# A change to a kernel

A Trainium2 kernel in Tile for eight cores. Each change is traced through the code before it is run; then its result is given, and at the end why.

## The inputs

From the reference program:

~~~python
kernel_name = 'mk_conv_preact_d2_conv_nchw384_c98793'
~~~

The reference program's inputs, by name, type and shape, before any split over the cores:

~~~text
x: bfloat16 [2, 384, 128, 128]
L0_conv_w_qkv: bfloat16 [1152, 384]
L0_conv_w_dw: bfloat16 [1152, 1, 3, 3]
L0_conv_w_proj: bfloat16 [384, 384]
L0_conv_temperature: bfloat16 [8, 1, 1]
L0_conv_a1: bfloat16 [1]
L0_conv_a2: bfloat16 [1]
L0_conv_a3: bfloat16 [1]
L0_conv_a4: bfloat16 [1]
L1_conv_fft_filter: bfloat16 [384, 8, 5]
L1_conv_w_in: bfloat16 [384, 384]
L1_conv_w_dw: bfloat16 [384, 1, 3, 3]
L1_conv_w_out: bfloat16 [384, 192]
~~~

## The kernel

This version passes the check below. Parts that the changes do not touch are left out, as marked.

~~~python
import numpy as np
from concourse import mybir, bass
from concourse.libnrt import PhysicalAddress, get_dma_mask_from_physical, logical_to_physical_core_id
from concourse.kernels.custom_comms.operand import DstId, remote_transfer
BF = mybir.dt.bfloat16
F32 = mybir.dt.float32
AF = mybir.ActivationFunctionType
OP = mybir.AluOpType
AX = mybir.AxisListType
GROUPS = [list(range(8))]
def input_shard_spec():
    return {}
def _consts():
    c = np.arange(384)
    g = (c[:, None] // 12 == c[None, :] // 12).astype(np.float32)
    gm = g.reshape(3, 128, 384).transpose(1, 0, 2).copy()
    percore = np.zeros((8, 128, 4), np.float32)
    for r in range(8):
        percore[r, :, 0] = r // 4
        percore[r, :, 1] = 0.0 if r % 4 == 0 else 1.0
        percore[r, :, 2] = 0.0 if r % 4 == 3 else 1.0
    basis = []
# ... lines 23 to 48 left out
def kernel(tc, ins, outs):
# ... lines 50 to 52 left out
    V, S, G, PE = nc.vector, nc.scalar, nc.gpsimd, nc.tensor
# ... lines 54 to 59 left out
    s_d = nc.dram_tensor("s_d", [6, 255, 48], BF, kind="Internal")
    mt_d = nc.dram_tensor("mt_d", [2, 384, 384], BF, kind="Internal")
    F16 = mybir.dt.float16
    VM = 5
    PERM = [(0, 0, 128), (1, 192, 320), (2, 128, 192), (2, 320, 384)]
    import contextlib
    with contextlib.ExitStack() as es:
        P = es.enter_context(tc.sbuf_pool(name="P", bufs=1))
        es1 = es.enter_context(contextlib.ExitStack())
        PS = es1.enter_context(tc.tile_pool(name="PS", bufs=1, space=bass.MemoryType.PSUM))
        def mm():
            return PS.tile([128, 512], F32, name="mm", tag="mm", bufs=6)
        def mt(cols=1024):
            return PS.tile([128, 1024], BF, name="tr", tag="mm", bufs=6)
        def sm():
            return PS.tile([128, 512], F32, name="sm", tag="sm", bufs=1)
        bufA = P.tile([128, 13260], BF, name="bufA")
        bufB = P.tile([128, 13260], BF, name="bufB")
        bufV = P.tile([128, 12288], BF, name="bufV")
        bufY = P.tile([128, 24576], BF, name="bufY")
        ident = P.tile([128, 128], BF, name="ident")
        identf = P.tile([128, 128], F32, name="identf")
        gm = P.tile([128, 3, 384], BF, name="gm")
        pc = P.tile([128, 4], F32, name="pc")
        dg = P.tile([128, 27, 128], BF, name="dg")
        xo = bufA[:, 0:3 * 34 * 128].rearrange("p (k h w) -> p k h w", k=3, h=34)
        h0 = (pid % 4) * 32
        bi = pid // 4
        xrow = x[bass.ds(bi, 1), :, :, :].rearrange("b c h w -> (b c) h w").rearrange("(k p) h w -> p k h w", p=128)
        for k in range(3):
            nc.sync.dma_start(out=xo[:, k, 1:33, :], in_=xrow[:, k, bass.ds(h0, 32), :])
        wq = ins["L0_conv_w_qkv"]
        wdw = ins["L0_conv_w_dw"][:, :, :, :].rearrange("c o h w -> c (o h w)")
        wqkT = bufV[:, 5760:8064].rearrange("p (k c) -> p k c", k=3)
        wvT = bufV[:, 8064:9216].rearrange("p (k c) -> p k c", k=3)
        wpT = P.tile([48, 384], BF, name="wpT")
        wiT = P.tile([128, 3, 384], BF, name="wiT")
        woT = P.tile([128, 2, 384], BF, name="woT")
        dwv = P.tile([128, 3, 9], F32, name="dwv")
        dwl = P.tile([128, 3, 9], F32, name="dwl")
        f00 = P.tile([128, 3], F32, name="f00")
        wqk_r = bufV[0:96, 0:3072].rearrange("p (h c) -> p h c", h=8)
        wv_r = bufV[:, 3072:4224].rearrange("p (j c) -> p j c", j=3)
        dwv_r = P.tile([128, 3, 9], BF, name="dwv_r")
        V.memset(ident[:], 0.0)
        z = bufB[0:85, 0:864]
        V.memset(z, 0.0)
        G.affine_select(out=ident[:], in_=ident[:], pattern=[[-1, 128]], compare_op=OP.not_equal, fill=1.0, base=0, channel_multiplier=1)
        V.tensor_copy(out=identf[:], in_=ident[:])
# ... lines 109 to 117 left out
        with nc.allow_non_contiguous_dma(reason="tap scatter"):
            for t in range(3):
                for half in range(2):
                    src = wdw[bass.ds(pid * 48 + 384 * half, 48), :].rearrange("(q c) (d e) -> e q c d", q=3, e=3)[t]
                    nc.gpsimd.dma_start(out=s_d[3 * half:3 * half + 3, 126 + t, :].rearrange("q (c d) -> q c d", d=3), in_=src)
        def tp(srcs):
            t = mt()
            for (o, a, n, m) in srcs:
                PE.transpose(t[0:m, o:o + n], a, ident[0:n, 0:n])
            return t
        st1 = P.tile([128, 3, 2], F32, name="st1")
        bn = P.tile([128, 3, 5, 6], F32, name="bn")
        bno = P.tile([128, 3, 2], F32, name="bno")
        junk = bufV[:, 4224:5760]
        acc = P.tile([128, 3, 2], F32, name="acc")
# ... lines 133 to 139 left out
        sq1 = P.tile([128, 3], F32, name="sq1")
        V.tensor_tensor(out=sq1[:], in0=bno[:, :, 0], in1=bno[:, :, 0], op=OP.mult)
        V.tensor_tensor(out=bno[:, :, 1], in0=bno[:, :, 1], in1=sq1[:], op=OP.add)
        V.tensor_scalar(out=acc[:], in0=acc[:], scalar1=1.0 / 4096, scalar2=None, op0=OP.mult)
        V.scalar_tensor_tensor(out=st1[:], in0=bno[:], scalar=2560.0 / 4096, in1=acc[:], op0=OP.mult, op1=OP.add)
        warm = P.tile([128, 1], F32, name="warm")
        V.memset(warm[:], 1.0)
        S.activation(warm[:], warm[:], AF.Sqrt)
        def finish_stats(st, tag):
            sa = P.tile([128, 8, 6], F32, name="sa" + tag)
            with tc.collective(replica_groups=GROUPS, shared_outs=[sa[:]], sems=1) as cc:
                inc = cc.remote_dma_broadcast_einops(sa[:], st[:].rearrange("p a b -> p (a b)"), remote_sem=cc.sems[0], repeat="R p f -> S p R f")
                cc.wait_inc(cc.sems[0], inc, acquire=[sa[:]])
            ss = P.tile([128, 3, 2, 3], F32, name="ss" + tag)
            V.tensor_reduce(out=ss[:].rearrange("p k s b -> p b k s")[:, 0:2], in_=sa[:].rearrange("p (b q) (k s) -> p b k s q", b=2, k=3), axis=AX.X, op=OP.add)
            d = P.tile([128, 3, 2], F32, name="d" + tag)
            V.tensor_tensor(out=d[:], in0=ss[:, :, :, 1], in1=ss[:, :, :, 0], op=OP.subtract)
            V.scalar_tensor_tensor(out=ss[:, :, :, 2], in0=d[:], scalar=pc[:, 0:1], in1=ss[:, :, :, 0], op0=OP.mult, op1=OP.add)
            sp3 = P.tile([128, 3, 3, 6], BF, name="sp3" + tag)
            rem = P.tile([128, 3, 6], F32, name="rem" + tag)
            ssf = ss[:].rearrange("p k s b -> p k (s b)")
            V.tensor_copy(out=sp3[:, :, 0, :], in_=ssf)
            V.tensor_tensor(out=rem[:], in0=ssf, in1=sp3[:, :, 0, :], op=OP.subtract)
            V.tensor_copy(out=sp3[:, :, 1, :], in_=rem[:])
            V.tensor_tensor(out=sp3[:, :, 2, :], in0=rem[:], in1=sp3[:, :, 1, :], op=OP.subtract)
            q = sm()
            for k2 in range(3):
                ks = [k for k in range(3) if abs(k - k2) <= 1]
                for k in ks:
                    PE.matmul(q[:, k2 * 18:k2 * 18 + 18], lhsT=gm[:, k, k2 * 128:(k2 + 1) * 128], rhs=sp3[:, k].rearrange("p t s -> p (t s)"), start=(k == ks[0]), stop=(k == ks[-1]))
            mv = P.tile([128, 3, 2, 3], F32, name="mv" + tag)
            V.tensor_reduce(out=mv[:].rearrange("p k s b -> p k (s b)"), in_=q[:, 0:54].rearrange("p (k t s) -> p k s t", k=3, t=3), axis=AX.X, op=OP.add)
            V.tensor_scalar(out=mv[:], in0=mv[:], scalar1=1.0 / 48, scalar2=None, op0=OP.mult)
            r = P.tile([128, 3, 3], F32, name="r" + tag)
            V.tensor_tensor(out=r[:], in0=mv[:, :, 0, :], in1=mv[:, :, 0, :], op=OP.mult)
            V.tensor_tensor(out=r[:], in0=mv[:, :, 1, :], in1=r[:], op=OP.subtract)
            V.tensor_scalar(out=r[:], in0=r[:], scalar1=0.0, scalar2=1e-5, op0=OP.max, op1=OP.add)
            S.activation(r[:], r[:], AF.Sqrt)
            mf = P.tile([128, 3, 3], F32, name="mf" + tag)
            mh = P.tile([128, 3, 3, 2], BF, name="mh" + tag)
            V.tensor_scalar(out=mf[:], in0=mv[:, :, 0, :], scalar1=-1.0, scalar2=None, op0=OP.mult)
            V.tensor_copy(out=mh[:, :, :, 0], in_=mf[:])
            V.tensor_tensor(out=mh[:, :, :, 1], in0=mf[:], in1=mh[:, :, :, 0], op=OP.subtract)
            V.reciprocal(out=r[:], in_=r[:])
            return r, mh
        for k in range(3):
            t = tp([(h * 96, wqk_r[:, h, k * 128:(k + 1) * 128], 96, 128) for h in range(8)])
            V.tensor_copy(out=wqkT[:, k, :], in_=t[:, 0:768])
        for k in range(3):
            t = tp([(j * 128, wv_r[:, j, k * 128:(k + 1) * 128], 128, 128) for j in range(3)])
            S.activation(wvT[:, k, :], t[:, 0:384], AF.Copy)
        r1, mh1 = finish_stats(st1, "1")
        wqs = P.tile([128, 3, 768], F16, name="wqs")
        wvs = P.tile([128, 3, 384], F16, name="wvs")
        bq = P.tile([128, 768], F32, name="bq")
        bv = P.tile([128, 3], F32, name="bv")
        mB = P.tile([128, 3, 2, 128], BF, name="mB")
        def scale_w(dst, src, r):
            V.tensor_scalar(out=dst[:, 0, :], in0=src[:, 0, :], scalar1=r[:, 0, 2:3], scalar2=None, op0=OP.mult)
            S.activation(dst[:, 1, :], src[:, 1, :], AF.Copy, scale=r[:, 1, 2:3])
            V.tensor_scalar(out=dst[:, 2, :], in0=src[:, 2, :], scalar1=r[:, 2, 2:3], scalar2=None, op0=OP.mult)
        scale_w(wqs, wqkT, r1)
        V.tensor_copy(out=mB[:], in_=mh1[:, :, 2, :].unsqueeze(3).broadcast_to([128, 3, 2, 128]))
        for half in range(2):
            q = mm()
            for k in range(3):
                for i in range(2):
                    PE.matmul(q[:, 0:384], lhsT=mB[:, k, i, :], rhs=wqs[:, k, half * 384:half * 384 + 384], start=(k == 0 and i == 0), stop=(k == 2 and i == 1))
            S.activation(bq[:, half * 384:half * 384 + 384], q[:, 0:384], AF.Copy)
        scale_w(wvs, wvT, r1)
        one = P.tile([128, 1], F32, name="one")
        V.tensor_scalar(out=one[:], in0=r1[:, 0, 0:1], scalar1=0.0, scalar2=1.0, op0=OP.mult, op1=OP.add)
        def bias_cols(dst, ws, mh):
            q = sm()
            for j in range(3):
                for k in range(3):
                    PE.matmul(q[:, 2 * j:2 * j + 2], lhsT=ws[:, k, j * 128:(j + 1) * 128], rhs=mh[:, k, 2, :], start=(k == 0), stop=(k == 2))
            V.tensor_reduce(out=dst[:], in_=q[:, 0:6].rearrange("p (j s) -> p j s", s=2), axis=AX.X, op=OP.add)
        bias_cols(bv, wvs, mh1)
        ysh = bufY[:].rearrange("p (r q n) -> p r q n", r=8, q=4)
        with tc.sbuf_pool(name="X", bufs=1) as X, tc.collective(replica_groups=GROUPS, shared_outs=[ysh], sems=1) as cc:
            inc = 0
            for ck in range(4):
                snd = X.tile([128, 8, 8, 96], BF, name="snd", bufs=2)
                for row in range(8):
                    for half in range(2):
                        q = mm()
                        for k in range(3):
                            PE.matmul(q[:, 0:384], lhsT=xo[:, k, 1 + 8 * ck + row, :], rhs=wqs[:, k, half * 384:half * 384 + 384], start=(k == 0), stop=(k == 2))
                        V.tensor_tensor(out=snd[:, 4 * half:4 * half + 4, row, :], in0=q[:, 0:384].rearrange("p (r c) -> p r c", r=4), in1=bq[:, half * 384:half * 384 + 384].rearrange("p (r c) -> p r c", r=4), op=OP.add)
                inc += cc.remote_dma_broadcast_einops(ysh[:, :, ck, :], snd[:].rearrange("p s h c -> p s (h c)"), remote_sem=cc.sems[0], rearrange="R p S n -> S p R n")
            cc.wait_inc(cc.sems[0], inc, acquire=[ysh])
        yv = bufB[:].rearrange("p (k h w) -> p k h w", k=3, h=34)
        v = bufV[:].rearrange("p (k n) -> p k n", k=3)
        G.memset(yv[:, :, :, 0:1], 0.0)
        G.memset(yv[:, :, :, 129:130], 0.0)
        V.tensor_scalar(out=dwv[:], in0=dwv_r[:], scalar1=one[:], scalar2=None, op0=OP.mult)
        for j in range(3):
            for tt in range(9):
                G.tensor_scalar(out=dg[:, j * 9 + tt, :], in0=ident[:], scalar1=dwv[:, j, tt:tt + 1], scalar2=None, op0=OP.mult)
        def dwconv(q, src, j, ch, taps=range(9)):
            for tt in taps:
                dy, dx = tt // 3, tt % 3
                PE.matmul(q[:], lhsT=dg[:, j * 9 + tt, :], rhs=src[:, j, 4 * ch + dy:4 * ch + dy + 4, dx:dx + 128], start=(tt == taps[0]), stop=(tt == taps[-1]))
        def v_unit_pe(u):
            ch, j = u // 3, u % 3
            q = mm()
            dwconv(q, yv, j, ch)
            S.activation(v[:, j, ch * 512:(ch + 1) * 512], q[:], AF.Copy)
        def v_unit(u):
            ch, j = u // 3, u % 3
            q = mm()
            dwconv(q, yv, j, ch, range(9 - VM))
            prev = q[:].rearrange("p (h w) -> p h w", w=128)
            for tt in range(9 - VM, 9):
                dy, dx = tt // 3, tt % 3
                if tt == 8:
                    dst = v[:, j, ch * 512:(ch + 1) * 512].rearrange("p (h w) -> p h w", w=128)
                else:
                    da = P.tile([128, 4, 128], F32, name="da", bufs=3)
                    dst = da[:]
                V.scalar_tensor_tensor(out=dst, in0=yv[:, j, 4 * ch + dy:4 * ch + dy + 4, dx:dx + 128], scalar=dwv[:, j, tt:tt + 1], in1=prev, op0=OP.mult, op1=OP.add)
                prev = dst
        units = list(range(24))
        for g, (r0, n) in enumerate([(0, 2)] + [(2 + 4 * i, 4) for i in range(8)]):
            for j in range(3):
                q = mm()
                for k in range(3):
                    PE.matmul(q[:, 0:n * 128], lhsT=wvs[:, k, j * 128:(j + 1) * 128], rhs=xo[:, k, r0:r0 + n, :].rearrange("p h w -> p (h w)"), start=(k == 0), stop=(k == 2))
                S.activation(yv[:, j, r0:r0 + n, 1:129], q[:, 0:n * 128].rearrange("p (h w) -> p h w", w=128), AF.Identity, bias=bv[:, j:j + 1])
            if g == 0:
                G.tensor_scalar(out=yv[:, :, 0, :], in0=yv[:, :, 0, :], scalar1=pc[:, 1:2], scalar2=None, op0=OP.mult)
            if g == 8:
                G.tensor_scalar(out=yv[:, :, 33, :], in0=yv[:, :, 33, :], scalar1=pc[:, 2:3], scalar2=None, op0=OP.mult)
            if g >= 2:
                v_unit(units.pop(0))
        pb = P.tile([48, 2, 48], BF, name="pb")
        mth = P.tile([48, 2, 384], BF, name="mth")
        tmpr = P.tile([48, 1], BF, name="tmpr")
        temp = P.tile([48, 1], F32, name="temp")
        av_r = P.tile([48, 4], BF, name="av_r")
        av = P.tile([48, 4], F32, name="av")
        ones = P.tile([96, 96], F32, name="ones")
        G.memset(ones[:], 1.0)
        dftm = P.tile([128, 2, 128], BF, name="dftm")
        ftab = P.tile([128, 384], F32, name="ftab")
        with tc.sbuf_pool(name="W", bufs=1) as W, tc.sbuf_pool(name="Q", bufs=1) as Q:
            def t_load(qd):
                T = Q.tile([128, 128, 48], BF, name="T", bufs=2)
                sap = s_d[:, :, :]
                nc.sync.dma_start(out=T[:].rearrange("p a b -> p (a b)"), in_=bass.AP(sap.tensor, qd * 255 * 48, [[48, 128], [1, 128 * 48]]))
                return T
            yqs = [bufY[:, b * 12288:(b + 1) * 12288].rearrange("p (h c) -> p h c", c=96) for b in range(2)]
            Ts = [t_load(0), t_load(1)]
            wp_r = W.tile([128, 3, 48], BF, name="wp_r")
            wi_r = W.tile([128, 3, 384], BF, name="wi_r")
            wo_r = W.tile([128, 3, 192], BF, name="wo_r")
            fl_r = W.tile([128, 3, 40], BF, name="fl_r")
            dwl_r = W.tile([128, 3, 9], BF, name="dwl_r")
            dff = W.tile([128, 2, 128], F32, name="dff")
            sel = W.tile([40, 128], F32, name="sel")
            flT = W.tile([40, 384], F32, name="flT")
            fl = ins["L1_conv_fft_filter"][:, :, :].rearrange("c u v -> c (u v)")
            w1dw = ins["L1_conv_w_dw"][:, :, :, :].rearrange("c o h w -> c (o h w)")
            dq = nc.gpsimd
            dq.dma_start(out=wp_r[:], in_=ins["L0_conv_w_proj"][:, bass.ds(pid * 48, 48)].rearrange("(j p) c -> p j c", p=128))
            dq.dma_start(out=tmpr[:], in_=ins["L0_conv_temperature"][bass.ds(pid, 1), :, :].rearrange("a b c -> a (b c)").broadcast_to([48, 1]))
            for i in range(4):
                dq.dma_start(out=av_r[:, i:i + 1], in_=ins["L0_conv_a%d" % (i + 1)][:].unsqueeze(0).broadcast_to([48, 1]))
            for (j, lo, hi) in PERM:
                p0 = 64 if lo == 320 else 0
                n = hi - lo
                dq.dma_start(out=wi_r[p0:p0 + n, j, :], in_=ins["L1_conv_w_in"][lo:hi, :])
                dq.dma_start(out=fl_r[p0:p0 + n, j, :], in_=fl[lo:hi, :])
                dq.dma_start(out=dwl_r[p0:p0 + n, j, :], in_=w1dw[lo:hi, :])
            dq.dma_start(out=wo_r[:], in_=ins["L1_conv_w_out"][:, :].rearrange("(j p) c -> p j c", p=128))
# ... lines 316 to 318 left out
            for qd in range(6):
                T = Ts[qd]
                for b in range(2):
                    yq = yqs[b]
                    for c4 in range(4):
                        q = mm()
                        for cc_ in range(4):
                            c = c4 * 4 + cc_
                            cg = qd * 16 + c
                            o = cc_ * 128
                            PE.matmul(q[:, o:o + 128], lhsT=T[:, :, 3 * c + 1], rhs=yq[:, :, cg], start=True, stop=False)
                            PE.matmul(q[:, o + 1:o + 128], lhsT=T[:, :, 3 * c], rhs=yq[:, 0:127, cg], start=False, stop=False)
                            PE.matmul(q[:, o:o + 127], lhsT=T[:, :, 3 * c + 2], rhs=yq[:, 1:128, cg], start=False, stop=True)
                        S.activation(yq[:, :, qd * 16 + c4 * 4:qd * 16 + c4 * 4 + 4].rearrange("p h c -> p c h"), q[:].rearrange("p (c h) -> p c h", c=4), AF.Copy)
                        cnt += 1
                        if cnt % 4 == 2 and len(units) > 4:
                            v_unit(units.pop(0))
                if qd < 4:
                    Ts.append(t_load(qd + 2))
            V.tensor_copy(out=temp[:], in_=tmpr[:])
            V.tensor_copy(out=av[:], in_=av_r[:])
            t = tp([(j * 128, wp_r[:, j, :], 128, 48) for j in range(3)])
            V.tensor_copy(out=wpT[:], in_=t[0:48, 0:384])
            S.activation(warm[:], warm[:], AF.Exp)
            gs = P.tile([96, 2, 96], F32, name="gs")
            for b in range(2):
                gq = PS.tile([96, 96], F32, name="gq", tag="gq", bufs=1)
                for h in range(128):
                    PE.matmul(gq[:], lhsT=yqs[b][:, h, :], rhs=yqs[b][:, h, :], start=(h == 0), stop=(h == 127))
                V.tensor_copy(out=gs[:, b, :], in_=gq[:])
            xr = xo[:, :, 1:33, :]
            x1 = bufY[:, 0:12288].rearrange("p (k r a h w) -> p k r a h w", k=3, r=4, a=8, h=8)
            for pr in range(4):
                for k in range(3):
                    G.tensor_copy(out=x1[:, k, pr], in_=xr[:, k, 8 * pr:8 * pr + 8, :].rearrange("p h (a w) -> p a h w", a=8))
            id3 = identf[0:96, 0:96].unsqueeze(1).broadcast_to([96, 2, 96])
            dd = P.tile([96, 2, 96], F32, name="dd")
            n2 = P.tile([96, 2], F32, name="n2")
            V.tensor_tensor(out=dd[:], in0=gs[:], in1=id3, op=OP.mult)
            V.tensor_reduce(out=n2[:], in_=dd[:], axis=AX.X, op=OP.add)
            V.tensor_scalar(out=n2[:], in0=n2[:], scalar1=1e-24, scalar2=None, op0=OP.max)
            S.activation(n2[:], n2[:], AF.Sqrt)
# ... lines 361 to 364 left out
            at = P.tile([48, 2, 48], F32, name="at")
            wk = P.tile([48, 2, 48], F32, name="wk")
            top = P.tile([48, 2, 40], F32, name="top")
# ... lines 368 to 370 left out
            nm = P.tile([48, 2], F32, name="nm")
            ex = P.tile([48, 2, 48], F32, name="ex")
# ... lines 373 to 382 left out
            em = P.tile([48, 2, 4, 48], F32, name="em")
            sv = P.tile([48, 2, 4], F32, name="sv")
# ... lines 385 to 390 left out
            pa = P.tile([48, 2, 48], F32, name="pa")
# ... lines 392 to 398 left out
            with tc.collective(replica_groups=GROUPS, shared_outs=[mt_d.ap()], sems=1) as cc:
                inc = cc.remote_dma_broadcast_einops(mt_d.ap(), mth[:], remote_sem=cc.sems[0], repeat="R d b o -> S b (R d) o")
                cc.wait_inc(cc.sems[0], inc, acquire=[mt_d.ap()])
            while units:
                v_unit_pe(units.pop(0))
# ... lines 404 to 414 left out
            S.activation(flT[:], t[0:40, 0:384], AF.Copy)
            q = mm()
            PE.matmul(q[:, 0:384], lhsT=sel[:], rhs=flT[:], start=True, stop=True)
            S.activation(ftab[:], q[:, 0:384], AF.Copy)
            for j in range(3):
                for tt in range(9):
                    G.tensor_scalar(out=dg[:, j * 9 + tt, :], in0=ident[:], scalar1=dwl[:, j, tt:tt + 1], scalar2=None, op0=OP.mult)
        with tc.sbuf_pool(name="L", bufs=1) as L, contextlib.ExitStack() as es3:
            mts = P.tile([128, 3, 384], BF, name="mts")
            nc.sync.dma_start(out=mts[:], in_=mt_d[bass.ds(bi, 1), :, :].rearrange("b c o -> (b c) o").rearrange("(k p) o -> p k o", p=128))
            hg = L.tile([128, 8, 768], BF, name="hg")
            S.activation(warm[:], warm[:], AF.Sqrt)
            a1 = P.tile([128, 2, 3, 8], F32, name="a1")
            x1f = bufY[:, 0:12288].rearrange("p (k n) -> p k n", k=3)
            for ch in range(8):
                for j in range(3):
                    q = mm()
                    for k in range(3):
                        PE.matmul(q[:], lhsT=mts[:, k, j * 128:(j + 1) * 128], rhs=v[:, k, (ch // 2) * 1024:(ch // 2 + 1) * 1024].rearrange("p (h a w) -> p a h w", h=8, a=8)[:, 4 * (ch % 2):4 * (ch % 2) + 4], start=(k == 0), stop=(k == 2))
                    xs_ = x1f[:, j, ch * 512:(ch + 1) * 512]
                    V.scalar_tensor_tensor(out=xs_, in0=q[:], scalar=1.0, in1=xs_, op0=OP.mult, op1=OP.add, accum_out=a1[:, 0, j, ch:ch + 1])
                    jk = hg[:, (3 * ch + j) % 8, 0:512]
                    if ch > 2 and (ch * 3 + j) % 3 == 2:
                        V.scalar_tensor_tensor(out=jk, in0=xs_, scalar=1.0, in1=xs_, op0=OP.mult, op1=OP.mult, accum_out=a1[:, 1, j, ch:ch + 1])
                    else:
                        S.activation(jk, xs_, AF.Square, accum_out=a1[:, 1, j, ch:ch + 1])
            st2 = P.tile([128, 3, 2], F32, name="st2")
            V.tensor_reduce(out=st2[:].rearrange("p k s -> p s k"), in_=a1[:], axis=AX.X, op=OP.add)
            V.tensor_scalar(out=st2[:], in0=st2[:], scalar1=1.0 / 4096, scalar2=None, op0=OP.mult)
            r2, mh2 = finish_stats(st2, "2")
            S.activation(warm[:], warm[:], AF.Gelu)
            wis = P.tile([128, 3, 384], F16, name="wis")
            bi_ = P.tile([128, 3], F32, name="bi_")
            scale_w(wis, wiT, r2)
            bias_cols(bi_, wis, mh2)
            V.tensor_tensor(out=bi_[:], in0=bi_[:], in1=f00[:], op=OP.mult)
            f = bufB[:].rearrange("p (k h w) -> p k h w", k=3, h=34)
# ... lines 452 to 454 left out
            PL = es3.enter_context(tc.tile_pool(name="PL", bufs=1, space=bass.MemoryType.PSUM))
            def bank(tag):
                return PL.tile([128, 512], F32, name=tag, tag=tag, bufs=2)
            def front(prs):
                pairs = [(pr, a) for pr in prs for a in range(8)]
                tpxs, sps = {}, {}
                for tick in range(len(pairs) + 8):
                    if tick < len(pairs):
# ... lines 463 to 466 left out
                        tpx = L.tile([128, 384], BF, name="tpx", bufs=3)
# ... lines 468 to 470 left out
                    if 0 <= p < len(pairs):
                        q2 = bank("q2")
                        PE.matmul(q2[:, 0:384], lhsT=dftm[:, 0, :], rhs=tpxs.pop(p)[:], start=True, stop=True)
                        sp = L.tile([128, 384], BF, name="sp", bufs=8)
# ... lines 475 to 477 left out
                    if 0 <= h < len(pairs) // 4 and j < 3:
                        qf = bank("qf")
                        for a in range(4):
                            PE.matmul(qf[:, a * 128:(a + 1) * 128], lhsT=sps[4 * h + a][:, j * 128:(j + 1) * 128], rhs=dftm[:, 1, :], start=True, stop=True)
                        pr, half = pairs[4 * h][0], h % 2
                        dst = f[:, j, 1 + 8 * pr:9 + 8 * pr, 1 + 64 * half:65 + 64 * half].rearrange("p h (a w) -> p a h w", a=4)
                        src = qf[:].rearrange("p (a h w) -> p a h w", a=4, h=8)
                        if j % 2 == 0:
                            S.activation(dst, src, AF.Identity, bias=bi_[:, j:j + 1])
                        else:
                            V.tensor_scalar(out=dst, in0=src, scalar1=bi_[:, j:j + 1], scalar2=None, op0=OP.add)
                    yield
            hb = L.tile([128, 3, 2, 128], BF, name="hb")
            hv = hg[:].rearrange("p r (k s w) -> p r k s w", k=3, s=2)
            late = L.tile([128, 1], F32, name="late")
            pcl = L.tile([128, 2], F32, name="pcl")
            def halo_send():
                V.tensor_copy(out=hb[:, :, 0, :], in_=f[:, :, 1, 1:129])
                V.tensor_copy(out=hb[:, :, 1, :], in_=f[:, :, 32, 1:129])
                with tc.collective(replica_groups=GROUPS, shared_outs=[hg[:]], sems=1) as cc:
                    inc = cc.remote_dma_broadcast_einops(hg[:], hb[:].rearrange("p k r w -> p (k r w)"), remote_sem=cc.sems[0], repeat="R p f -> S p R f")
                    cc.wait_inc(cc.sems[0], inc, acquire=[hg[:]])
            def halo_take(after):
                V.tensor_scalar(out=late[:], in0=after, scalar1=1.0, scalar2=1.0, op0=OP.min, op1=OP.max)
                V.tensor_scalar(out=pcl[:], in0=pc[:, 1:3], scalar1=late[:], scalar2=None, op0=OP.mult)
                V.tensor_scalar(out=f[:, :, 0:1, 1:129], in0=hv[:, bass.ds((pid + 7) % 8, 1), :, 1, :].rearrange("p r k w -> p k r w"), scalar1=pcl[:, 0:1], scalar2=None, op0=OP.mult)
                V.tensor_scalar(out=f[:, :, 33:34, 1:129], in0=hv[:, bass.ds((pid + 1) % 8, 1), :, 0, :].rearrange("p r k w -> p k r w"), scalar1=pcl[:, 1:2], scalar2=None, op0=OP.mult)
            for _ in front([0, 1]):
                pass
            rbs = [t_.rearrange("p (r n) -> p r n", r=8) for t_ in (bufV[:], bufY[:, 12288:24576], bufA[:, 0:12288])]
            order = [1, 2, 3, 4, 5, 6, 0, 7]
            rest = front([2, 3])
            g0s, g1s, obs = {}, {}, {}
            def advance(k):
                for _ in range(k):
                    next(rest, None)
            def dwc(j, ch):
                q = bank("dw")
                dwconv(q, f, j, ch)
                return q
            def piece_out(n):
                ch = order[n]
                ob = L.tile([128, 3, 512], BF, name="ob", bufs=2)
                obs[n] = ob
                for j in range(3):
                    q = bank("dw")
                    PE.matmul(q[:], lhsT=woT[:, 0, j * 128:(j + 1) * 128], rhs=g0s[n][:], start=True, stop=False)
                    PE.matmul(q[:], lhsT=woT[0:64, 1, j * 128:(j + 1) * 128], rhs=g1s[n][:], start=False, stop=True)
                    V.tensor_tensor(out=ob[:, j, :].rearrange("p (h a w) -> p h a w", h=4, a=8), in0=q[:].rearrange("p (h a w) -> p h a w", h=4, a=8), in1=x1[:, j, ch // 2, :, 4 * (ch % 2):4 * (ch % 2) + 4, :].rearrange("p a h w -> p h a w"), op=OP.add)
                rb = rbs[n % 3]
                with tc.collective(replica_groups=GROUPS, shared_outs=[rb], sems=1, alternate_barrier_sems=True) as cc:
                    for arm in tc.SwitchCoreId([mybir.EngineType.Pool, mybir.EngineType.SP], n=128):
                        r = arm.logical % 8
                        tgt = logical_to_physical_core_id(arm.logical - r, 0, trn_type="TRN2")
                        def put(rr, src):
                            b_, hh = rr // 4, (rr % 4) * 32 + 4 * ch
                            nc.sync.dma_start(out=out[b_, :, hh:hh + 4, :].rearrange("(k p) h w -> p k (h w)", p=128), in_=src)
                        if r != 0:
                            pa_ = PhysicalAddress.from_phys(tgt)
                            mask = get_dma_mask_from_physical(arm.pa.phys, tgt)
                            cc.remote_dma_fused([remote_transfer(dst_ids=[DstId(rid=pa_.rid, pnc=pa_.pnc)], dma_engine_mask=mask, remote_sem=cc.sems[0].sem, src=obs[n][:].rearrange("p a b -> p (a b)"), dst=rb[:, r])])
                        else:
                            put(0, obs[n][:])
                            cc.wait_entry_barrier(synchronizes=[rb])
                            inc = sum(bin(get_dma_mask_from_physical(logical_to_physical_core_id(arm.logical + i, 0, trn_type="TRN2"), tgt)).count("1") for i in range(1, 8))
                            cc.wait_inc(cc.sems[0], inc, acquire=[rb])
                            for rr in range(1, 8):
                                put(rr, rb[:, rr].rearrange("p (k n) -> p k n", k=3))
            for n, ch in enumerate(order):
                if n == 6:
                    halo_take(g0s[4][:, 0:1])
                ge = L.tile([128, 512], BF, name="ge", bufs=2)
                ge1 = L.tile([64, 512], BF, name="ge1", bufs=2)
                g0s[n] = L.tile([128, 512], BF, name="g0", bufs=2)
                g1s[n] = L.tile([64, 512], BF, name="g1", bufs=2)
                qa = dwc(0, ch)
                S.activation(ge[:], qa[:], AF.Gelu)
                advance(8 if n == 1 else 0)
                if n > 0:
                    piece_out(n - 1)
                qb = dwc(1, ch)
                V.tensor_tensor(out=g0s[n][:], in0=qb[:], in1=ge[:], op=OP.mult)
                advance(8 if n == 1 else 0)
                qc = dwc(2, ch)
                S.activation(ge1[:], qc[0:64, :], AF.Gelu)
                V.tensor_tensor(out=g1s[n][:], in0=qc[64:128, :], in1=ge1[:], op=OP.mult)
                advance(8 if n == 1 else 0)
                if n == 1:
                    halo_send()
            piece_out(7)
~~~

## The check

Each version is built for the chip and then run in the instruction-level simulator with its race detector on. The run must end, and the outputs must be finite and agree with the reference within bounds. A version can fail by a data race, a semaphore race, a deadlock, NaN or inf, wrong values, a read of memory that it has not written, or a refusal by the build. The simulator fills memory that was never written with NaN and refuses most reads of bytes that still belong to an earlier tile. Tile gives a tile its slot at its first write; tiles of one tag take their slots in the order in which the code first writes them, while other ready work may be reordered; a deadlock over slots is found when the kernel is built.

## Change 1, to the kernel above

~~~diff
--- before.py
+++ after.py
@@ -60,7 +60,7 @@
     s_d = nc.dram_tensor("s_d", [6, 255, 48], BF, kind="Internal")
     mt_d = nc.dram_tensor("mt_d", [2, 384, 384], BF, kind="Internal")
     F16 = mybir.dt.float16
-    VM = 5
+    VP = 2
     PERM = [(0, 0, 128), (1, 192, 320), (2, 128, 192), (2, 320, 384)]
     import contextlib
     with contextlib.ExitStack() as es:
@@ -68,9 +68,9 @@
         es1 = es.enter_context(contextlib.ExitStack())
         PS = es1.enter_context(tc.tile_pool(name="PS", bufs=1, space=bass.MemoryType.PSUM))
         def mm():
-            return PS.tile([128, 512], F32, name="mm", tag="mm", bufs=6)
+            return PS.tile([128, 512], F32, name="mm", tag="mm", bufs=4)
         def mt(cols=1024):
-            return PS.tile([128, 1024], BF, name="tr", tag="mm", bufs=6)
+            return PS.tile([128, 1024], BF, name="tr", tag="mm", bufs=4)
         def sm():
             return PS.tile([128, 512], F32, name="sm", tag="sm", bufs=1)
         bufA = P.tile([128, 13260], BF, name="bufA")
@@ -181,54 +181,35 @@
             V.tensor_copy(out=mh[:, :, :, 0], in_=mf[:])
             V.tensor_tensor(out=mh[:, :, :, 1], in0=mf[:], in1=mh[:, :, :, 0], op=OP.subtract)
             V.reciprocal(out=r[:], in_=r[:])
-            return r, mh
+            return r, mh, mf
         for k in range(3):
             t = tp([(h * 96, wqk_r[:, h, k * 128:(k + 1) * 128], 96, 128) for h in range(8)])
             V.tensor_copy(out=wqkT[:, k, :], in_=t[:, 0:768])
         for k in range(3):
             t = tp([(j * 128, wv_r[:, j, k * 128:(k + 1) * 128], 128, 128) for j in range(3)])
             S.activation(wvT[:, k, :], t[:, 0:384], AF.Copy)
-        r1, mh1 = finish_stats(st1, "1")
-        wqs = P.tile([128, 3, 768], F16, name="wqs")
-        wvs = P.tile([128, 3, 384], F16, name="wvs")
-        bq = P.tile([128, 768], F32, name="bq")
-        bv = P.tile([128, 3], F32, name="bv")
-        mB = P.tile([128, 3, 2, 128], BF, name="mB")
+        r1, _, mf1 = finish_stats(st1, "1")
         def scale_w(dst, src, r):
             V.tensor_scalar(out=dst[:, 0, :], in0=src[:, 0, :], scalar1=r[:, 0, 2:3], scalar2=None, op0=OP.mult)
             S.activation(dst[:, 1, :], src[:, 1, :], AF.Copy, scale=r[:, 1, 2:3])
             V.tensor_scalar(out=dst[:, 2, :], in0=src[:, 2, :], scalar1=r[:, 2, 2:3], scalar2=None, op0=OP.mult)
-        scale_w(wqs, wqkT, r1)
-        V.tensor_copy(out=mB[:], in_=mh1[:, :, 2, :].unsqueeze(3).broadcast_to([128, 3, 2, 128]))
-        for half in range(2):
-            q = mm()
-            for k in range(3):
-                for i in range(2):
-                    PE.matmul(q[:, 0:384], lhsT=mB[:, k, i, :], rhs=wqs[:, k, half * 384:half * 384 + 384], start=(k == 0 and i == 0), stop=(k == 2 and i == 1))
-            S.activation(bq[:, half * 384:half * 384 + 384], q[:, 0:384], AF.Copy)
-        scale_w(wvs, wvT, r1)
-        one = P.tile([128, 1], F32, name="one")
-        V.tensor_scalar(out=one[:], in0=r1[:, 0, 0:1], scalar1=0.0, scalar2=1.0, op0=OP.mult, op1=OP.add)
         def bias_cols(dst, ws, mh):
             q = sm()
             for j in range(3):
                 for k in range(3):
                     PE.matmul(q[:, 2 * j:2 * j + 2], lhsT=ws[:, k, j * 128:(j + 1) * 128], rhs=mh[:, k, 2, :], start=(k == 0), stop=(k == 2))
             V.tensor_reduce(out=dst[:], in_=q[:, 0:6].rearrange("p (j s) -> p j s", s=2), axis=AX.X, op=OP.add)
-        bias_cols(bv, wvs, mh1)
-        ysh = bufY[:].rearrange("p (r q n) -> p r q n", r=8, q=4)
-        with tc.sbuf_pool(name="X", bufs=1) as X, tc.collective(replica_groups=GROUPS, shared_outs=[ysh], sems=1) as cc:
-            inc = 0
-            for ck in range(4):
-                snd = X.tile([128, 8, 8, 96], BF, name="snd", bufs=2)
-                for row in range(8):
-                    for half in range(2):
-                        q = mm()
-                        for k in range(3):
-                            PE.matmul(q[:, 0:384], lhsT=xo[:, k, 1 + 8 * ck + row, :], rhs=wqs[:, k, half * 384:half * 384 + 384], start=(k == 0), stop=(k == 2))
-                        V.tensor_tensor(out=snd[:, 4 * half:4 * half + 4, row, :], in0=q[:, 0:384].rearrange("p (r c) -> p r c", r=4), in1=bq[:, half * 384:half * 384 + 384].rearrange("p (r c) -> p r c", r=4), op=OP.add)
-                inc += cc.remote_dma_broadcast_einops(ysh[:, :, ck, :], snd[:].rearrange("p s h c -> p s (h c)"), remote_sem=cc.sems[0], rearrange="R p S n -> S p R n")
-            cc.wait_inc(cc.sems[0], inc, acquire=[ysh])
+        one = P.tile([128, 1], F32, name="one")
+        V.tensor_scalar(out=one[:], in0=r1[:, 0, 0:1], scalar1=0.0, scalar2=1.0, op0=OP.mult, op1=OP.add)
+        nmr = P.tile([128, 3], F32, name="nmr")
+        V.tensor_tensor(out=nmr[:], in0=mf1[:, :, 2], in1=r1[:, :, 2], op=OP.mult)
+        xn = xo.bitcast(F16)
+        for n, (ra, rb_) in enumerate([(1, 3), (3, 9), (0, 1), (9, 17), (17, 25), (25, 34)]):
+            for k in range(3):
+                if k == 1:
+                    S.activation(xn[:, k, ra:rb_, :], xo[:, k, ra:rb_, :], AF.Identity, scale=r1[:, k, 2:3], bias=nmr[:, k:k + 1])
+                else:
+                    (V if n < 2 or k == 0 else G).tensor_scalar(out=xn[:, k, ra:rb_, :], in0=xo[:, k, ra:rb_, :], scalar1=r1[:, k, 2:3], scalar2=nmr[:, k:k + 1], op0=OP.mult, op1=OP.add)
         yv = bufB[:].rearrange("p (k h w) -> p k h w", k=3, h=34)
         v = bufV[:].rearrange("p (k n) -> p k n", k=3)
         G.memset(yv[:, :, :, 0:1], 0.0)
@@ -248,10 +229,10 @@
             S.activation(v[:, j, ch * 512:(ch + 1) * 512], q[:], AF.Copy)
         def v_unit(u):
             ch, j = u // 3, u % 3
-            q = mm()
-            dwconv(q, yv, j, ch, range(9 - VM))
+            q = PS.tile([128, 512], F32, name="vu", tag="vu", bufs=2)
+            dwconv(q, yv, j, ch, range(VP))
             prev = q[:].rearrange("p (h w) -> p h w", w=128)
-            for tt in range(9 - VM, 9):
+            for tt in range(VP, 9):
                 dy, dx = tt // 3, tt % 3
                 if tt == 8:
                     dst = v[:, j, ch * 512:(ch + 1) * 512].rearrange("p (h w) -> p h w", w=128)
@@ -261,17 +242,51 @@
                 V.scalar_tensor_tensor(out=dst, in0=yv[:, j, 4 * ch + dy:4 * ch + dy + 4, dx:dx + 128], scalar=dwv[:, j, tt:tt + 1], in1=prev, op0=OP.mult, op1=OP.add)
                 prev = dst
         units = list(range(24))
-        for g, (r0, n) in enumerate([(0, 2)] + [(2 + 4 * i, 4) for i in range(8)]):
+        Ta = P.tile([128, 128, 48], BF, name="Ta")
+        def t_load(T, qd):
+            sap = s_d[:, :, :]
+            nc.sync.dma_start(out=T[:].rearrange("p a b -> p (a b)"), in_=bass.AP(sap.tensor, qd * 255 * 48, [[48, 128], [1, 128 * 48]]))
+            return T
+        t_load(Ta, 0)
+        vgroups = [(0, 2)] + [(2 + 4 * i, 4) for i in range(8)]
+        def v_in(g):
+            r0, n = vgroups[g]
             for j in range(3):
                 q = mm()
                 for k in range(3):
-                    PE.matmul(q[:, 0:n * 128], lhsT=wvs[:, k, j * 128:(j + 1) * 128], rhs=xo[:, k, r0:r0 + n, :].rearrange("p h w -> p (h w)"), start=(k == 0), stop=(k == 2))
-                S.activation(yv[:, j, r0:r0 + n, 1:129], q[:, 0:n * 128].rearrange("p (h w) -> p h w", w=128), AF.Identity, bias=bv[:, j:j + 1])
+                    PE.matmul(q[:, 0:n * 128], lhsT=wvT[:, k, j * 128:(j + 1) * 128], rhs=xn[:, k, r0:r0 + n, :].rearrange("p h w -> p (h w)"), start=(k == 0), stop=(k == 2))
+                S.activation(yv[:, j, r0:r0 + n, 1:129], q[:, 0:n * 128].rearrange("p (h w) -> p h w", w=128), AF.Copy)
             if g == 0:
                 G.tensor_scalar(out=yv[:, :, 0, :], in0=yv[:, :, 0, :], scalar1=pc[:, 1:2], scalar2=None, op0=OP.mult)
             if g == 8:
                 G.tensor_scalar(out=yv[:, :, 33, :], in0=yv[:, :, 33, :], scalar1=pc[:, 2:3], scalar2=None, op0=OP.mult)
-            if g >= 2:
+        ysh = bufY[:].rearrange("p (r q n) -> p r q n", r=8, q=4)
+        with tc.sbuf_pool(name="X", bufs=1) as X, tc.collective(replica_groups=GROUPS, shared_outs=[ysh], sems=1) as cc:
+            inc = 0
+            for ck in range(4):
+                snd = X.tile([128, 8, 8, 96], BF, name="snd", bufs=2)
+                for row in range(8):
+                    for half in range(2):
+                        q = mm()
+                        for k in range(3):
+                            PE.matmul(q[:, 0:384], lhsT=xn[:, k, 1 + 8 * ck + row, :], rhs=wqkT[:, k, half * 384:half * 384 + 384], start=(k == 0), stop=(k == 2))
+                        dst = snd[:, 4 * half:4 * half + 4, row, :]
+                        src = q[:, 0:384].rearrange("p (r c) -> p r c", r=4)
+                        if ck == 0 and half == 0 and row > 1:
+                            V.tensor_copy(out=dst, in_=src)
+                        else:
+                            S.activation(dst, src, AF.Copy)
+                    if ck > 0 and row == 2:
+                        v_in(2 + ck)
+                    if ck > 0 and row in (1, 5):
+                        v_unit(units.pop(0))
+                inc += cc.remote_dma_broadcast_einops(ysh[:, :, ck, :], snd[:].rearrange("p s h c -> p s (h c)"), remote_sem=cc.sems[0], rearrange="R p S n -> S p R n")
+                if ck == 0:
+                    for g in range(3):
+                        v_in(g)
+            cc.wait_inc(cc.sems[0], inc, acquire=[ysh])
+            for g in range(6, 9):
+                v_in(g)
                 v_unit(units.pop(0))
         pb = P.tile([48, 2, 48], BF, name="pb")
         mth = P.tile([48, 2, 384], BF, name="mth")
@@ -284,13 +299,9 @@
         dftm = P.tile([128, 2, 128], BF, name="dftm")
         ftab = P.tile([128, 384], F32, name="ftab")
         with tc.sbuf_pool(name="W", bufs=1) as W, tc.sbuf_pool(name="Q", bufs=1) as Q:
-            def t_load(qd):
-                T = Q.tile([128, 128, 48], BF, name="T", bufs=2)
-                sap = s_d[:, :, :]
-                nc.sync.dma_start(out=T[:].rearrange("p a b -> p (a b)"), in_=bass.AP(sap.tensor, qd * 255 * 48, [[48, 128], [1, 128 * 48]]))
-                return T
+            Tb = Q.tile([128, 128, 48], BF, name="Tb")
             yqs = [bufY[:, b * 12288:(b + 1) * 12288].rearrange("p (h c) -> p h c", c=96) for b in range(2)]
-            Ts = [t_load(0), t_load(1)]
+            Ts = [Ta, t_load(Tb, 1)]
             wp_r = W.tile([128, 3, 48], BF, name="wp_r")
             wi_r = W.tile([128, 3, 384], BF, name="wi_r")
             wo_r = W.tile([128, 3, 192], BF, name="wo_r")
@@ -301,7 +312,7 @@
             flT = W.tile([40, 384], F32, name="flT")
             fl = ins["L1_conv_fft_filter"][:, :, :].rearrange("c u v -> c (u v)")
             w1dw = ins["L1_conv_w_dw"][:, :, :, :].rearrange("c o h w -> c (o h w)")
-            dq = nc.gpsimd
+            dq = nc.sync
             dq.dma_start(out=wp_r[:], in_=ins["L0_conv_w_proj"][:, bass.ds(pid * 48, 48)].rearrange("(j p) c -> p j c", p=128))
             dq.dma_start(out=tmpr[:], in_=ins["L0_conv_temperature"][bass.ds(pid, 1), :, :].rearrange("a b c -> a (b c)").broadcast_to([48, 1]))
             for i in range(4):
@@ -331,10 +342,10 @@
                             PE.matmul(q[:, o:o + 127], lhsT=T[:, :, 3 * c + 2], rhs=yq[:, 1:128, cg], start=False, stop=True)
                         S.activation(yq[:, :, qd * 16 + c4 * 4:qd * 16 + c4 * 4 + 4].rearrange("p h c -> p c h"), q[:].rearrange("p (c h) -> p c h", c=4), AF.Copy)
                         cnt += 1
-                        if cnt % 4 == 2 and len(units) > 4:
+                        if cnt % 5 == 2 and len(units) > 5:
                             v_unit(units.pop(0))
                 if qd < 4:
-                    Ts.append(t_load(qd + 2))
+                    Ts.append(t_load(Ts[qd], qd + 2))
             V.tensor_copy(out=temp[:], in_=tmpr[:])
             V.tensor_copy(out=av[:], in_=av_r[:])
             t = tp([(j * 128, wp_r[:, j, :], 128, 48) for j in range(3)])
@@ -347,6 +358,8 @@
                     PE.matmul(gq[:], lhsT=yqs[b][:, h, :], rhs=yqs[b][:, h, :], start=(h == 0), stop=(h == 127))
                 V.tensor_copy(out=gs[:, b, :], in_=gq[:])
             xr = xo[:, :, 1:33, :]
+            for k in range(3):
+                nc.sync.dma_start(out=xr[:, k], in_=xrow[:, k, bass.ds(h0, 32), :])
             x1 = bufY[:, 0:12288].rearrange("p (k r a h w) -> p k r a h w", k=3, r=4, a=8, h=8)
             for pr in range(4):
                 for k in range(3):
@@ -441,9 +454,9 @@
             st2 = P.tile([128, 3, 2], F32, name="st2")
             V.tensor_reduce(out=st2[:].rearrange("p k s -> p s k"), in_=a1[:], axis=AX.X, op=OP.add)
             V.tensor_scalar(out=st2[:], in0=st2[:], scalar1=1.0 / 4096, scalar2=None, op0=OP.mult)
-            r2, mh2 = finish_stats(st2, "2")
+            r2, mh2, _ = finish_stats(st2, "2")
             S.activation(warm[:], warm[:], AF.Gelu)
-            wis = P.tile([128, 3, 384], F16, name="wis")
+            wis = P.tile([128, 3, 384], BF, name="wis")
             bi_ = P.tile([128, 3], F32, name="bi_")
             scale_w(wis, wiT, r2)
             bias_cols(bi_, wis, mh2)
@@ -552,16 +565,16 @@
                 g1s[n] = L.tile([64, 512], BF, name="g1", bufs=2)
                 qa = dwc(0, ch)
                 S.activation(ge[:], qa[:], AF.Gelu)
-                advance(8 if n == 1 else 0)
+                advance((0, 5, 3)[n] if n < 3 else 0)
                 if n > 0:
                     piece_out(n - 1)
                 qb = dwc(1, ch)
                 V.tensor_tensor(out=g0s[n][:], in0=qb[:], in1=ge[:], op=OP.mult)
-                advance(8 if n == 1 else 0)
+                advance((0, 5, 3)[n] if n < 3 else 0)
                 qc = dwc(2, ch)
                 S.activation(ge1[:], qc[0:64, :], AF.Gelu)
                 V.tensor_tensor(out=g1s[n][:], in0=qc[64:128, :], in1=ge1[:], op=OP.mult)
-                advance(8 if n == 1 else 0)
-                if n == 1:
+                advance((0, 5, 3)[n] if n < 3 else 0)
+                if n == 2:
                     halo_send()
             piece_out(7)
~~~

### Trace

1. Hunks in order.
- `VM = 5` becomes `VP = 2`.
- Tag `mm` (also used by `mt`) goes from 6 to 4 bufs.
- `finish_stats` also returns `mf`.
- `wqs`, `wvs`, `bq`, `bv`, `mB` go. `nmr` and `xn = xo.bitcast(F16)` arrive, with x normalised in place in bufA.
- `v_unit` takes a new PSUM tag `vu`, bufs 2, with 2 PE taps and 7 V taps.
- `Ta` goes into pool P, `t_load` takes a tile, and `v_in(g)` is split out. The q/k send loop now interleaves `v_in` and `v_unit`, and reads `wqkT` and `wvT`.
- Pool Q holds one `Tb`; `Ts` alternates Ta and Tb.
- `dq` becomes `nc.sync`.
- The unit cadence in the correlation loop becomes `cnt % 5`, `> 5`.
- x is reloaded into `xr`.
- `wis` becomes BF.
- `advance` is spread over n = 1 and 2, and `halo_send` moves to n = 2.

2. PSUM banks. Tags: mm 4 + sm 1 + vu 2 + gq 1 = 8 banks of 2 KiB, and the Trainium skill's PSUM page gives 8 per partition. A `v_unit` holds a vu bank until its first `scalar_tensor_tensor` reads `prev`. That read needs only PE results and a `da` slot (3 bufs, each consumed by the next tap). No circular wait over slots appears.

3. In-place normalisation. `xn` overlays `xo` byte for byte, both 2-byte types. The six row ranges (1,3), (3,9), (0,1), (9,17), (17,25), (25,34) cover rows 0..33 once each. Each op reads and writes identical addresses, so no element is read after being replaced. k=1 goes to S with pointer scale and bias, k=0 to V, k=2 to V or G; all operands are SBUF, legal for each. `nmr = mf1[..2] * r1[..2]` is -mean times 1/std, since `V.reciprocal(out=r[:], ...)` precedes the return. The algebra holds.

4. Mixed operand types: BF `wvT` against F16 `xn` in one matmul. Before the change, BF `xo` met F16 `wqs`, so the mix itself is one the builder takes. The bias columns with `wis` in BF meet `mh` in BF, a uniform pair.

5. Who owns the bytes of `wqkT` and `wvT` now? They are views: `wqkT = bufV[:, 5760:8064]` and `wvT = bufV[:, 8064:9216]`, rows of 768 and 384 per k. Before the change `scale_w(wqs, wqkT, r1)` and `scale_w(wvs, wvT, r1)` copied them into separate tiles before any `v` write. Those copies are removed, so the views must survive to the last q/k matmul and the last `v_in`.

6. Writes to the same buffer: `v = bufV[:].rearrange("p (k n) -> p k n", k=3)`, n = 4096. At tt = 8, `v_unit(u)` writes columns j*4096 + ch*512 onward, 512 wide.
- u=0: 0..511. u=1: 4096..4607.
- u=2 (ch 0, j 2): 8192..8703.
- u=3: 512..1023. u=4: 4608..5119.
- u=5 (ch 1, j 2): 8704..9215.
- u=6: 1024..1535. u=7: 5120..5631. u=8: 9216..9727.

For `wqkT` the first intruder is u=10 (ch 3, j 1), 5632..6143, which is popped in the correlation loop after all q/k matmuls, so `wqkT` survives.

7. For `wvT`: k=0 is 8064..8447, k=1 is 8448..8831, k=2 is 8832..9215. Unit 2 covers 256 of the 384 columns of k=0 and 256 of k=1; unit 5 covers the remainder of k=1 and all of k=2. When are they traced? `if ck > 0 and row in (1, 5): v_unit(units.pop(0))`:
- ck=1: row 1 → u0, row 2 → `v_in(3)`, row 5 → u1.
- ck=2: row 1 → u2, row 2 → `v_in(4)`, row 5 → u3.
- ck=3: row 1 → u4, row 2 → `v_in(5)`, row 5 → u5.
- Then g = 6, 7, 8, each `v_in` followed by u6, u7, u8.

So `v_in(4)` reads `lhsT=wvT[:, k, j * 128:(j + 1) * 128]` after unit 2 wrote over it. For k=0, columns 128..383 (j = 1 and 2) hold convolution output; for k=1, columns 0..255 (j = 0 and 1) do. Every j is hit. `v_in(6)` to `v_in(8)` find almost all of `wvT` replaced.

8. Could ordering rescue it? Tile tracks accesses on bufV and makes the later read wait on the earlier write, so the read faithfully returns the v values. It is ordered, hence no race, and the bytes are written, hence no NaN fill. Group 4 feeds yv rows 14..17, and groups 5..8 rows 18..33. About the lower 20 of the 34 rows of v input are wrong but finite.

9. SBUF space, since Ta (12288) replaces 11532 bytes of removed tiles. P, with each tile rounded to 32 bytes: big buffers 126784, constants through dg 10016, weights 4960, small statistics 544, two `finish_stats` sets 1664, `one` and `nmr` 64, Ta 12288, da 6144, pb..ftab 4288, gs/dd/n2 1568, at..pa 3456, mts..bi_ 4864: 176640. Pool L adds hg 12288, tpx 2304, sp 6144, hb 1536, late and pcl 64, ob 6144, and ge, ge1, g0, g1 8192: 36672. Sum 213312 against about 208 KiB. Without the rounding, about 840 bytes less, it fits at about 212470. Whether P reserves every tile for its whole life is not printed, and some tiles may lie in omitted lines. A refusal for space is therefore possible but not established.

10. T tiles. `Ts = [Ta, Tb]`; at qd=0 `t_load(Ts[0], 2)` refills Ta after its matmuls, at qd=3 `Ts[3]` = Tb takes 5. Sequence Ta, Tb, Ta, Tb, Ta, Tb; each refill is a tracked write after reads. Closed.

11. `dq = nc.sync`. The Trainium skill's DMA page ties casts to GpSimd. `xo`, a BF tile, was already loaded from `x` on sync, and `tmpr` BF is later copied to F32 `temp`, which fits bf16 inputs. No cast is visible.

12. x reload. `nc.sync.dma_start(out=xr[:, k], ...)` restores rows 1..32 before `G.tensor_copy(out=x1...)`; xn's readers precede it. The residual is unnormalised x again, as needed.

13. Front split. n=1 advances 15 ticks and n=2 advances 9, 24 in total, which matches 16 pairs + 8. At n=2, ch=3 reads f rows 12..17, and row 17 is pr=2's first. Whether tick 15 has finished pr=2 depends on the omitted lag lines; a lag of 8 would end its second half exactly at tick 14. `halo_send` follows the 24th tick, and `halo_take` comes at n=6. No printed line breaks it.

14. Weighing. The overwrite of `wvT` by units 2 and 5 before `v_in(4)` to `v_in(8)` follows from printed column ranges and holds on every schedule. The space total straddles the limit by an unprinted rule and is the lesser risk, though it would come first. The forecast is a build that runs to its end with finite, wrong outputs.

Verdict before the run: it gives wrong values (chance of passing: 5 in 100).

### Result

The version was refused by the build.

~~~text
ValueError: Not enough space for pool "L" with 35.8125 kb per partition, max_allocated=0 in MemoryType.SB. There was 35.34375 kb per partition left
Pool allocated at kernel.py:484
~~~

## Trying a fix

Step 9 applies: pool "L" needs 35.8125 kb, 35.34375 kb is left; Ta's 12288 bytes displaced 11532. Dropping one of three 2048-byte `da` buffers suffices: each tap reads only its predecessor. Steps 5 to 8 found the hidden `wvT` fault, so `wvT` moves to columns unit 11 first overwrites.

~~~diff
--- before.py
+++ after.py
@@ -92,5 +92,5 @@
         wdw = ins["L0_conv_w_dw"][:, :, :, :].rearrange("c o h w -> c (o h w)")
         wqkT = bufV[:, 5760:8064].rearrange("p (k c) -> p k c", k=3)
-        wvT = bufV[:, 8064:9216].rearrange("p (k c) -> p k c", k=3)
+        wvT = bufV[:, 9728:10880].rearrange("p (k c) -> p k c", k=3)
         wpT = P.tile([48, 384], BF, name="wpT")
         wiT = P.tile([128, 3, 384], BF, name="wiT")
@@ -238,5 +238,5 @@
                     dst = v[:, j, ch * 512:(ch + 1) * 512].rearrange("p (h w) -> p h w", w=128)
                 else:
-                    da = P.tile([128, 4, 128], F32, name="da", bufs=3)
+                    da = P.tile([128, 4, 128], F32, name="da", bufs=2)
                     dst = da[:]
                 V.scalar_tensor_tensor(out=dst, in0=yv[:, j, 4 * ch + dy:4 * ch + dy + 4, dx:dx + 128], scalar=dwv[:, j, tt:tt + 1], in1=prev, op0=OP.mult, op1=OP.add)
~~~

The shortage is 480 bytes and the patch frees 2048, leaving 1568 spare. Units 0 to 7 precede `v_in(8)` and none touches columns 9728 to 10879; unit 11 comes in the correlation loop. Two `da` slots suffice for the in-order chain. Left-out lines might use those columns of `bufV`, and the split of `advance` rests on a left-out lag. Rounding with `wis` in BF is a small further risk. Chance of passing: 82 in 100.

The patched version passed the check.

The run confirms that the space fits and that nothing else in the patched version fails the check; it was not run on a chip. The patch cures the space fault. It gives up only the third `da` buffer. No run tested the `wvT` move alone, so it rests on the printed column ranges. Whether left-out lines use columns 9728 to 10879 of `bufV` was a guess about unprinted code, and the pass shows no harm from it.

## Why change 1 failed

A pool must fit in what the open pools leave; the message shows that rule, and the Trainium skill's SBUF page gives about 208 KiB usable. In 32-byte slots P grew by 768 bytes, and before the change L had a margin of only 288.

A view owns no bytes: it holds its data only until the next write to those bytes. The removed F16 copies, `wqs` and `wvs`, had been made before any write to `v`, and that protected the weights.

On a chip. The build refuses this version, so no program exists and nothing reaches a chip.

The trace in hindsight. Step 9 reached the place and went wrong in weighing it. It summed L at exactly the message's figure and P at 176640, giving 213312 against about 208 KiB. It then doubted the rounding and whether P keeps every tile, and wrote "possible but not established". It also gave tiles in omitted lines as a reason for doubt, although such tiles in P can only raise the sum. The printed tiles alone exceed the limit by 480 bytes in 32-byte slots. The growth of P with L unchanged was never set against the margin that the passing kernel had.

Step 14 conceded that a space refusal "would come first", yet forecast wrong values.

Steps 5 to 8 hold against the code, but no run showed wrong values from the overwrite: the patched version moves `wvT` together with the cure for space.

To carry over. When a change makes a pool that stays open larger, sum the printed tiles of all open pools in allocation slots. If that already exceeds the limit, forecast a refusal ahead of any run-time fault.
